# A change to a kernel

A Trainium2 kernel in raw Bass. Each change is traced through the code before it is run; then its result is given, and at the end why.

## The inputs

The reference program's inputs, by name, type and shape:

~~~text
x: float32 [8, 100, 512]
ctx_2048: float32 [8, 361, 512]
itok_BxS_0_1023: int32 [8, 100]
mask_BxS2_ik0: int32 [8, 361]
mask_BxS2_ff1: float32 [8, 361]
L0_xattn_W_kvc: float32 [512, 128]
L0_xattn_W_dq: float32 [512, 192]
L0_xattn_W_uq: float32 [192, 2048]
L0_xattn_W_qr: float32 [192, 1024]
L0_xattn_W_uk: float32 [128, 2048]
L0_xattn_W_kr: float32 [128, 64]
L0_xattn_W_uv: float32 [128, 2048]
L0_xattn_W_o: float32 [2048, 512]
L0_ffn_router_w: float32 [512, 8]
L0_ffn_gate_up_w: float32 [8, 512, 512]
L0_ffn_down_w: float32 [8, 256, 512]
L0_ffn_shared_gate_w: float32 [512, 256]
L0_ffn_shared_up_w: float32 [512, 256]
L0_ffn_shared_down_w: float32 [256, 512]
L1_xattn_Wq: float32 [512, 512]
L1_xattn_bq: float32 [512]
L1_xattn_Wk: float32 [512, 512]
L1_xattn_bk: float32 [512]
L1_xattn_Wv: float32 [512, 512]
L1_xattn_bv: float32 [512]
L1_xattn_Wo: float32 [512, 512]
L1_xattn_bo: float32 [512]
L1_xattn_ln_gamma: float32 [512]
L1_xattn_ln_beta: float32 [512]
L1_xattn_residual_scale: float32 []
L1_ffn_w1: float32 [2048, 512]
L1_ffn_w2: float32 [512, 2048]
L2_xattn_Wq: float32 [512, 512]
L2_xattn_bq: float32 [512]
L2_xattn_Wk: float32 [512, 512]
L2_xattn_bk: float32 [512]
L2_xattn_Wv: float32 [512, 512]
L2_xattn_bv: float32 [512]
L2_xattn_Wo: float32 [512, 512]
L2_xattn_bo: float32 [512]
L2_ffn_w_gate_up: float32 [4096, 512]
L2_ffn_w_down: float32 [512, 2048]
L3_xattn_Wq: float32 [512, 512]
L3_xattn_bq: float32 [512]
L3_xattn_Wk: float32 [512, 512]
L3_xattn_bk: float32 [512]
L3_xattn_Wv: float32 [512, 512]
L3_xattn_bv: float32 [512]
L3_xattn_Wqf: float32 [64, 32]
L3_xattn_Wkf: float32 [64, 32]
L3_xattn_Wo: float32 [512, 512]
L3_xattn_bo: float32 [512]
L3_ffn_topk_idx: int32 [2, 256, 4]
L3_ffn_topk_weight: float32 [2, 256, 4]
L3_ffn_gate_weight: float32 [16, 352, 512]
L3_ffn_up_weight: float32 [16, 352, 512]
L3_ffn_down_weight: float32 [16, 512, 352]
~~~

## The kernel

This version passes the check below. Parts that the changes do not touch are left out, as marked.

~~~python
from contextlib import ExitStack
import concourse.bass as bass
import numpy as np
from concourse import mybir
ALU = mybir.AluOpType
ACT = mybir.ActivationFunctionType
AX = mybir.AxisListType
F32 = mybir.dt.float32
F32R = mybir.dt.float32r
BF16 = mybir.dt.bfloat16
I32 = mybir.dt.int32
P = 128
D = 512
KD = D // P
B, S = 8, 100
T = B * S
HALF = T // 2
C = 361
# ... lines 19 to 59 left out
    def sb(self, ctx, name, shape, dt=F32):
        return ctx.enter_context(self.nc.sbuf_tensor(name, shape, dt))
def wait(engine, semaphore, value):
    if isinstance(value, int) and value <= 0:
        return
    engine.wait_ge(semaphore, value)
# ... lines 66 to 71 left out
        mm = pe.matmul(outs[i], weight_lo, moving[i][0], start=False, stop=last)
    return mm
class Norm:
    GROUP = 2
    def __init__(self, c, source, number, backs_before, splits_before, bank_of, batches=B):
        self.c, self.source, self.bank_of, self.batches = c, source, bank_of, batches
        self.before, self.groups_before = number * B, number * (B // self.GROUP)
# ... lines 79 to 100 left out
    def deviation(self, act, g):
        c, cut = self.c, slice(g * self.GROUP, (g + 1) * self.GROUP)
        act.wait_ge(c.sem("ln_moments"), self.before + (g + 1) * self.GROUP)
        act.activation(c.ln_std[0:S, cut], c.ln_moments[0:S, cut, 1], ACT.Sqrt, bias=c.eps[0:S, 0:1]).then_inc(
            c.sem("ln_std"), 1)
    def inverse(self, dve, g):
        c, cut = self.c, slice(g * self.GROUP, (g + 1) * self.GROUP)
        dve.wait_ge(c.sem("ln_std"), self.groups_before + g + 1)
        dve.reciprocal(c.ln_inverse[0:S, cut], c.ln_std[0:S, cut]).then_inc(c.sem("ln_inverse"), 1)
# ... lines 110 to 112 left out
    def normalise(self, act, b):
        c = self.c
        act.wait_ge(c.sem("ln_shift"), self.groups_before + b // self.GROUP + 1)
# ... lines 116 to 118 left out
        act.activation(self.row(b), self.bank(b)[0:S, :], ACT.Identity, bias=c.ln_shift[0:S, b:b + 1],
                       scale=c.ln_inverse[0:S, b:b + 1]).then_inc(c.sem("ln_rows"), 1)
# ... lines 121 to 210 left out
    def __init__(self, name, index, chunks, blocks, tokens, scale, slabs_at, experts=0):
        self.name, self.index, self.chunks, self.blocks = name, index, chunks, blocks
        self.tokens = tokens
        self.scale = scale
# ... lines 215 to 331 left out
def ffn_pe(c, pe, st):
# ... lines 333 to 335 left out
    def gate_up(chunk, q):
        if st.scale != "none":
# ... lines 338 to 340 left out
            for (a, b), out in zip(st.halves, st.views(c, 2)):
                pe.wait_ge(c.sem(st.name + "_ones"), 1)
                ones = st.ones[0:st.experts, :]
# ... lines 344 to 347 left out
        if isinstance(chunk, int) and chunk == 0 and st.scale == "none":
            start = 2
            for h, (a, b) in enumerate(st.halves):
                wait_for_input(c, pe, st, 4 * h + 4)
                for j in range(2):
                    pe.wait_ge(c.sem(st.name + "_gu_split"), j + 1)
                    for k in range(KD):
                        w = slice(k * P, (k + 1) * P)
# ... lines 356 to 362 left out
        for j in range(start, 2 * nb):
# ... lines 364 to 366 left out
            else:
                wait(pe, c.sem(st.name + up_read), chunk * nb + j // 2)
                if j == 1 and st.scale != "none":
                    pe.wait_ge(c.sem(st.name + "_scale_copied"), chunk + 1)
            outs = st.views(c, 0 if j % 2 == 0 else 2)
            for k in range(KD):
                w = slice(k * P, (k + 1) * P)
# ... lines 374 to 377 left out
    def last_unit(h, m):
# ... lines 379 to 381 left out
        for k in range(nb):
            tile = m * nb + k
            j, w = tile // 4, slice(tile % 4 * P, (tile % 4 + 1) * P)
# ... lines 385 to 387 left out
    def down(chunk, q):
# ... lines 389 to 396 left out
        for m in range(KD):
# ... lines 398 to 403 left out
            for k in range(nb):
                tile = m * nb + k
                j, w = tile // 4, slice(tile % 4 * P, (tile % 4 + 1) * P)
# ... lines 407 to 410 left out
    if st.scale != "none":
        wait_for_input(c, pe, st)
    ffn_schedule(pe, st, gate_up, down)
def ffn_act(c, act, st):
# ... lines 415 to 417 left out
    def gate_up(chunk, q):
        if st.scale != "none":
# ... lines 420 to 429 left out
        for j in range(nb):
# ... lines 431 to 433 left out
            if st.scale == "before":
# ... lines 435 to 437 left out
            else:
                first = 1 if st.scale != "none" else 0
# ... lines 440 to 458 left out
def ffn_row(c, dve, st, chunk, q):
# ... lines 460 to 462 left out
    if isinstance(chunk, int) and chunk == 0:
        dve.tensor_copy(st.ones[:, :], c.ones[0:e, :]).then_inc(c.sem(st.name + "_ones"), 1)
    column = (c.identity[0:e, chunk:chunk + 1] if isinstance(chunk, int)
              else c.identity[0:e, bass.DynSlice(chunk, 1)])
# ... lines 467 to 472 left out
def ffn_dve(c, dve, st):
    nb, n = st.blocks, st.tokens
    first = 1 if st.scale != "none" else 0
    silu_done = c.sem(st.name + ("_silu" if st.scale == "before" else "_g_read"))
    def gate_up(chunk, q):
        units = chunk * (2 * nb + first) + first
        def finish(j):
            b = (q * nb + j) % 2
            dve.wait_ge(silu_done, chunk * nb + j + 1)
            if st.scale == "none":
# ... lines 483 to 503 left out
        for j in range(nb):
            b = (q * nb + j) % 2
            if st.scale == "before":
# ... lines 507 to 538 left out
    if st.scale == "before":
# ... lines 540 to 543 left out
class RoutedFfn(Ffn):
# ... lines 545 to 548 left out
    def s(self, name):
        return self.c.sem(f"{self.name}_{name}")
# ... lines 551 to 571 left out
        (self.expert_ids, self.lane_ids, self.tile_ids, self.from_ids, self.from_none, self.before, self.sooner) = (self.constants[:, int(a):int(b)] for a, b in zip(at, at[1:]))
# ... lines 573 to 672 left out
    def pe_ranks(self, c, pe):
        g, e, bank = B, self.ROUTED, c.psum[0:S, 7, 0:(B + 1) * self.ROUTED]
# ... lines 675 to 678 left out
        for x in range(1, g):
            pe.matmul(bank[:, x * e:g * e], c.ones[0:S, 0:S], member[:, 0:(g - x) * e], start=False, stop=x == g - 1)
        pe.wait_ge(self.s("ranks"), 2)
        pe.matmul(bank[:, g * e:(g + 1) * e], c.ones[0:S, 0:S], self.totals[:, :], start=True, stop=True).then_inc(
# ... lines 683 to 691 left out
    def pe_shared(self, c, pe, h, j):
        a, b = self.halves[h]
        pe.wait_ge(self.s("gu_split"), j + 1)
        for k in range(KD):
            w = slice(k * P, (k + 1) * P)
# ... lines 697 to 714 left out
    def pe_turn_x(self, c, pe, t):
# ... lines 716 to 718 left out
        for k in range(KD):
            mm = pe.transpose(c.psum[:, 4, k * P:(k + 1) * P], self.x_rows[:, t % self.ROWS, k * P:(k + 1) * P],
                              c.identity[:, :])
        mm.then_inc(self.s("x_units"), 1)
    def pe_turn_h(self, c, pe, t):
        pe.wait_ge(self.s("h"), t + 1)
        wait(pe, self.s("h_turned"), t)
        for k in range(2):
            mm = pe.transpose(c.psum[:, 5, k * P:(k + 1) * P], self.h[:, t % 2, k * P:(k + 1) * P], c.identity[:, :])
# ... lines 728 to 738 left out
    def pe_shared_down(self, c, pe, u):
        h, m = u // KD, u % KD
        a, b = self.halves[h]
        for k in range(2):
            tile = m * 2 + k
            j, w = tile // 4, slice(tile % 4 * P, (tile % 4 + 1) * P)
# ... lines 745 to 747 left out
    def pe_sum(self, c, pe, u):
# ... lines 749 to 751 left out
        for b in range(4):
            mm = pe.transpose(c.psum[:, self.LAST_BANKS[u], b * S:(b + 1) * S],
                              self.sum[:, 4 * h + b, m * P:(m + 1) * P], c.identity[0:S, 0:S])
        mm.then_inc(self.s("dn_units"), 1)
    def pe(self, c, pe):
# ... lines 757 to 771 left out
        for b in range(B):
            mm = pe.transpose(c.psum[0:S, 3, b * self.ROUTED:(b + 1) * self.ROUTED],
                              self.logits_turned[:, b * S:(b + 1) * S], c.identity[0:self.ROUTED, 0:self.ROUTED])
# ... lines 775 to 788 left out
        before = None
# ... lines 790 to 808 left out
    def act(self, c, act):
# ... lines 810 to 818 left out
        for h, (a, b) in enumerate(self.halves):
# ... lines 820 to 837 left out
        def turned(t):
# ... lines 839 to 847 left out
        turned(0)
        for t in range(self.TILES):
            act.wait_ge(self.s("gate_up_units"), t + 1)
            wait(act, self.s("h"), t - 1)
            act.activation(self.silu[:, t % 2, :], c.psum[:, t % 2, 0:self.INNER], ACT.Silu,
                           scale=self.slot_weights[:, t:t + 1]).then_inc(self.s("silu"), 1)
            if t + 1 < self.TILES:
                turned(t + 1)
# ... lines 856 to 859 left out
    def dve_ranking(self, c, dve):
# ... lines 861 to 865 left out
        other = self.logits[:, :, :].unsqueeze(2).broadcast_to([S, B, e, e])
        mine = self.logits[:, :, :].unsqueeze(3).broadcast_to([S, B, e, e])
# ... lines 868 to 871 left out
        dve.tensor_tensor(self.equal, self.equal, self.sooner[0:S, :, :].unsqueeze(1).broadcast_to([S, B, e, e]),
# ... lines 873 to 886 left out
    def dve_places(self, c, dve):
        g, k, e, step = B, self.TOP, self.ROUTED, self.s("ranking")
        bank = c.psum[0:S, 7, 0:(B + 1) * self.ROUTED]
# ... lines 890 to 893 left out
        by_expert = lambda x: x[:, :, :].unsqueeze(2).broadcast_to([S, g, k, e])
# ... lines 895 to 899 left out
        dve.tensor_tensor(upto, self.expert_ids[0:S, :].unsqueeze(1).broadcast_to([S, e, e]),
                          self.expert_ids[0:S, :].unsqueeze(2).broadcast_to([S, e, e]), ALU.is_le).then_inc(step, 1)
# ... lines 902 to 913 left out
        dve.tensor_tensor(upto, upto, self.expert_tiles[:, :].unsqueeze(1).broadcast_to([S, e, e]), ALU.mult).then_inc(
# ... lines 915 to 922 left out
        dve.tensor_tensor(self.tile[:, :, :], self.tile[:, :, :], self.starts[:, :].unsqueeze(1).broadcast_to([S, g, e]),
# ... lines 924 to 931 left out
        dve.tensor_tensor(self.lane_hits, self.own_lane[:, :].unsqueeze(2).broadcast_to([S, n, P]),
                          self.lane_ids[0:S, :].unsqueeze(1).broadcast_to([S, n, P]), ALU.is_equal).then_inc(parts, 1)
        hits = self.tile_values[:, :, 0, :]
        dve.tensor_tensor(hits, self.own_tile[:, :].unsqueeze(2).broadcast_to([S, n, t]),
                          self.tile_ids[0:S, :].unsqueeze(1).broadcast_to([S, n, t]), ALU.is_equal).then_inc(step, 1)
        dve.wait_ge(step, 26)
        dve.tensor_tensor(self.tile_values[:, :, 1, :], hits, self.from_ids[0:S, :].unsqueeze(2).broadcast_to([S, n, t]),
                          ALU.mult).then_inc(parts, 1)
        dve.wait_ge(parts, 2)
        dve.tensor_tensor(hits, hits, self.own_weight[:, :].unsqueeze(2).broadcast_to([S, n, t]), ALU.mult).then_inc(
            parts, 1)
    def dve_tables(self, c, dve):
# ... lines 944 to 953 left out
        dve.tensor_tensor(over, self.ends[:, :].unsqueeze(1).broadcast_to([S, t, e]),
                          self.tile_ids[0:S, :].unsqueeze(2).broadcast_to([S, t, e]), ALU.is_le).then_inc(step, 1)
# ... lines 956 to 1001 left out
class ChosenFfn:
# ... lines 1003 to 1008 left out
    def __init__(self, name, index, chunks, blocks, tokens, scale, slabs_at, experts):
# ... lines 1010 to 1012 left out
    def s(self, name):
        return self.c.sem(f"{self.name}_{name}")
# ... lines 1015 to 1031 left out
        self.expert_ids, self.lane_ids, self.tile_ids, self.token_ids, self.beyond, self.earlier = (
            self.constants[:, int(a):int(b)] for a, b in zip(at, at[1:]))
# ... lines 1034 to 1062 left out
    def early_dve(self, c, dve):
# ... lines 1064 to 1067 left out
        dve.tensor_tensor(self.chosen[:, :, :], self.names_f[:, :].unsqueeze(2).broadcast_to([P, g * k, e]),
                          self.expert_ids.unsqueeze(1).broadcast_to([P, g * k, e]), ALU.is_equal).then_inc(step, 1)
# ... lines 1070 to 1072 left out
    def early_pe(self, c, pe):
        g, e, bank = self.groups, self.experts, c.psum[:, 7, :]
# ... lines 1075 to 1078 left out
        for x in range(1, g):
            pe.matmul(bank[:, x * e:g * e], c.ones[:, :], member[:, 0:(g - x) * e], start=False, stop=x == g - 1)
        for x in range(g):
            mm = pe.matmul(bank[:, g * e:(g + 1) * e], c.ones[:, :], member[:, x * e:(x + 1) * e], start=x == 0,
# ... lines 1083 to 1085 left out
        g, e, step, bank = self.groups, self.experts, c.sem("places"), c.psum[:, 7, :]
# ... lines 1087 to 1099 left out
    def early_places(self, c, dve):
        g, k, e, step = self.groups, self.NAMES, self.experts, c.sem("places")
        flat, tiles = self.products, self.PLACES
        def spread(x):
            return x[:, :].unsqueeze(1).broadcast_to([P, e, e])
        upto = flat.rearrange("p (a b) -> p a b", a=e)
        dve.tensor_tensor(upto, self.expert_ids.unsqueeze(1).broadcast_to([P, e, e]),
                          self.expert_ids.unsqueeze(2).broadcast_to([P, e, e]), ALU.is_le).then_inc(step, 1)
        dve.wait_ge(step, 9)
        dve.tensor_tensor(upto, upto, spread(self.expert_tiles), ALU.mult).then_inc(step, 1)
# ... lines 1110 to 1114 left out
        dve.tensor_tensor(self.tile[:, :, :], self.tile[:, :, :], self.starts[:, :].unsqueeze(1).broadcast_to([P, g, e]),
# ... lines 1116 to 1120 left out
        by_expert = lambda x: x[:, :, :].unsqueeze(2).broadcast_to([P, g, k, e])
# ... lines 1122 to 1129 left out
        dve.tensor_tensor(flat.rearrange("p (n e) -> p n e", e=e), self.chosen[:, :, :],
                          self.name_weights[:, :].unsqueeze(2).broadcast_to([P, g * k, e]), ALU.mult).then_inc(step, 1)
# ... lines 1132 to 1142 left out
        for x in range(1, k):
            same = flat[:, x * g * k:x * g * k + g * x].rearrange("p (g k) -> p g k", g=g)
            dve.tensor_tensor(same, named[:, :, x:x + 1].broadcast_to([P, g, x]), named[:, :, 0:x],
# ... lines 1146 to 1154 left out
    def early_hits(self, c, dve):
        g, k, step, tiles = self.groups, self.NAMES, c.sem("places"), self.PLACES
        n = g * k
        dve.tensor_tensor(self.lane_hits, self.own_lane[:, :].unsqueeze(2).broadcast_to([P, n, P]),
                          self.lane_ids.unsqueeze(1).broadcast_to([P, n, P]), ALU.is_equal).then_inc(c.sem("table_parts"), 1)
        hits, ids = self.tile_values[:, :, 0, :], self.tile_values[:, :, 1, :]
        dve.tensor_tensor(hits, self.own_tile[:, :].unsqueeze(2).broadcast_to([P, n, tiles]),
                          self.tile_ids.unsqueeze(1).broadcast_to([P, n, tiles]), ALU.is_equal).then_inc(step, 1)
        dve.wait_ge(step, 31)
        dve.tensor_tensor(hits, hits, self.counts_once[:, :].unsqueeze(2).broadcast_to([P, n, tiles]), ALU.mult).then_inc(
# ... lines 1165 to 1170 left out
        dve.tensor_tensor(hits, hits, self.own_weight[:, :].unsqueeze(2).broadcast_to([P, n, tiles]), ALU.mult).then_inc(
            c.sem("table_parts"), 1)
    def early_tables(self, c, dve):
        e, step, tiles = self.experts, c.sem("places"), self.PLACES
        dve.wait_ge(c.sem("table_units"), 1)
        bank = c.psum[:, 5, 0:2 * tiles]
# ... lines 1177 to 1184 left out
        dve.tensor_tensor(over, self.ends[:, :].unsqueeze(1).broadcast_to([P, tiles, e]),
                          self.tile_ids.unsqueeze(2).broadcast_to([P, tiles, e]), ALU.is_le).then_inc(step, 1)
# ... lines 1187 to 1270 left out
        q, bank = t % self.BUFFERS, 2 * (t % 2)
# ... lines 1272 to 1281 left out
    def pe_turn_x(self, c, pe, t):
# ... lines 1283 to 1285 left out
        for k in range(KD):
            mm = pe.transpose(c.psum[:, 4, k * P:(k + 1) * P], self.x_rows[:, t % self.ROWS, k * P:(k + 1) * P],
                              c.identity[:, :])
        mm.then_inc(self.s("x_units"), 1)
    def pe_turn_h(self, c, pe, t):
        pe.wait_ge(self.s("h"), t + 1)
        wait(pe, self.s("h_turned"), t)
        for k, (a, z) in enumerate(self.INNER_TILES):
            mm = pe.transpose(c.psum[0:z - a, 5, k * P:(k + 1) * P], self.h[:, t % 2, a:z], c.identity[:, :])
        mm.then_inc(self.s("h_units"), 1)
    def pe_down(self, c, pe, t):
# ... lines 1297 to 1300 left out
        for k, (a, z) in enumerate(self.INNER_TILES):
# ... lines 1302 to 1304 left out
    def pe(self, c, pe):
# ... lines 1306 to 1321 left out
        for m in range(KD):
            for g in range(self.groups):
                mm = pe.transpose(c.psum[:, m, g * P:(g + 1) * P], self.sum[:, g, m * P:(m + 1) * P], c.identity[:, :])
            mm.then_inc(self.s("sum_units"), 1)
    def act(self, c, act):
        act.wait_ge(c.sem("residual_ready"), self.index + 1)
        half_rows(self.norm, act, 1)
        def turned(t):
# ... lines 1330 to 1333 left out
        def out(t):
            act.wait_ge(self.s("d_units"), t + 1)
            wait(act, self.s("added_up"), 16 * (t - 1))
            act.activation(self.y[:, t % 2, :], c.psum[:, 6 + t % 2, :], ACT.Copy,
                           scale=self.slot_weights[:, t:t + 1]).then_inc(self.s("y"), 1)
        act.wait_ge(c.sem("tables"), 1)
        turned(0)
        for t in range(self.TILES):
# ... lines 1342 to 1344 left out
            if t + 1 < self.TILES:
                turned(t + 1)
# ... lines 1347 to 1368 left out
HEADS, HD = 16, 32
GROUP = P // HD
KEY_TILES = [(0, P), (P, 2 * P), (2 * P, C)]
def batches(engine, body, in_full=False):
# ... lines 1373 to 1383 left out
def tokens_of(b):
    return slice(b * S, (b + 1) * S) if isinstance(b, int) else bass.DynSlice(b * S, S)
class Attention:
# ... lines 1387 to 1392 left out
    SCALE = 1.0 / float(HD) ** 0.5
# ... lines 1394 to 1410 left out
            self.w_raw = c.sb(start, n + "_w_raw", [P, self.RAW, 512])
        self.own_buffers(c, own)
    def own_buffers(self, c, own):
        n = self.name
        self.qh_hi, self.qh_lo = (c.sb(own, n + x, [P, KD, S], F32R) for x in ("_qh_hi", "_qh_lo"))
# ... lines 1416 to 1422 stand in the diff
            "p (t n) -> p t n", t=3)
    def s(self, name):
        return self.c.sem(f"{self.name}_{name}")
    def raw(self, i):
        return self.w_raw[:, i % self.RAW, :] if i < 12 else self.out_raw[:, i % 2, :]
# ... lines 1428 to 1510 left out
    def pe_keys(self, pe, b, q, m):
# ... lines 1512 to 1523 left out
        for k in range(KD):
            w = slice(k * P, (k + 1) * P)
# ... lines 1526 to 1530 left out
    def pe_values(self, pe, b, q, m):
        c, (a, z) = self.c, KEY_TILES[m]
# ... lines 1533 to 1552 left out
    def dve_values(self, dve, b, q, m):
        a, z = KEY_TILES[m]
# ... lines 1555 to 1562 left out
    def pe_project(self, pe, units, freed, moving):
        c = self.c
        for m in range(KD):
# ... lines 1566 to 1568 left out
            for k in range(KD):
                w = slice(k * P, (k + 1) * P)
# ... lines 1571 to 1605 left out
    def pe_out_unit(self, c, pe, h, m):
        u, t = h * KD + m, slice(h * HALF, (h + 1) * HALF)
# ... lines 1608 to 1611 left out
        for k in range(KD):
            w = slice(k * P, (k + 1) * P)
# ... lines 1614 to 1618 left out
        pe.wait_ge(self.s("q_copied"), KD)
        self.pe_first_scores(c, pe)
        self.pe_values(pe, 0, 0, 1)
        self.pe_values(pe, 0, 0, 2)
    def pe_first_scores(self, c, pe):
        self.pe_scores(c, pe, 0, 0, 0)
    def pe_after_batches(self, c, pe):
        self.pe_output(c, pe, B - 1, (B - 1) % 2, KD - 1)
    def pe_outputs_ready(self, pe):
        pe.wait_ge(self.s("o_lo"), B * KD)
        pe.wait_ge(self.s("w_split"), 16)
    def pe_second_units(self, c, pe, n):
        pe.wait_ge(self.s("out_read"), KD)
        pe.wait_ge(self.s("o"), B * KD)
        half_turn(n, pe, 0)
# ... lines 1634 to 1719 left out
        self.dve_finish(c, dve)
        dve.nop().then_inc(c.sem("residual_ready"), 1)
    def dve_start(self, c, dve):
        self.dve_queries(c, dve, 0)
    def dve_finish(self, c, dve):
        self.dve_last_output(c, dve)
        self.dve_project(c, dve)
    def dve_last_output(self, c, dve):
        self.dve_output(c, dve, B - 1, KD - 1)
        self.dve_output_low(c, dve, B - 1, KD - 1)
    def dve_read_unit(self, c, dve, h, m):
        dve.wait_ge(self.s("out_units"), h * KD + m + 1)
        into = c.residual[:, m, h * HALF:(h + 1) * HALF]
        dve.scalar_tensor_tensor(into, c.psum[:, self.out_bank(h, m), 0:HALF], self.bias("bo", m), into,
                                 ALU.add, ALU.add).then_inc(self.s("out_read"), 1)
    def dve_project(self, c, dve):
# ... lines 1736 to 1744 left out
            n.low(dve, 3)
        else:
            tail_dve(dve, n, lambda h, m: self.dve_read_unit(c, dve, h, m))
        dve.wait_ge(self.s("out_read"), 2 * KD)
    def pe_batch(self, c, pe, b, q, more):
        for m in range(KD):
            i = b * 4 + m
            if m < 3:
                self.pe_scores(c, pe, b, q, m + 1)
            elif more:
                self.pe_scores(c, pe, b + 1, 1 - q, 0)
            if m:
                self.pe_output(c, pe, b, q, m - 1)
            elif not isinstance(b, int) or b:
                self.pe_output(c, pe, b - 1, 1 - q, KD - 1)
            if more:
                self.pe_keys(pe, b + 1, 1 - q, m)
            else:
# ... lines 1763 to 1769 stand in the diff
                if g % 2 == 0:
                    pe.wait_ge(self.s("exps"), i * GROUP + g + 2)
                for t, (a, z) in enumerate(KEY_TILES):
                    mm = pe.transpose(c.psum[0:z - a, 4 + t, g * S:(g + 1) * S], self.probs[:, m % 2, g, a:z],
                                      c.identity[0:S, 0:S])
            mm.then_inc(self.s("t_units"), 1)
            if more and m < 3:
# ... lines 1777 to 1795 stand in the diff
        if m == 0:
            pe.wait_ge(self.s("qh_hi"), b + 1)
            pe.wait_ge(self.s("qh_lo"), b + 1)
        pe.wait_ge(self.s("k_lo"), i + 1)
        wait(pe, self.s("exps"), i * GROUP)
        for n, (heads, keys) in enumerate(((self.qh_hi, self.k_hi), (self.qh_hi, self.k_lo), (self.qh_lo, self.k_hi))):
            for g in range(GROUP):
                rows = slice(g * HD, (g + 1) * HD)
                mm = pe.matmul(c.psum[0:S, g, 0:CP], heads[rows, m, :], keys[rows, q, m, :], start=n == 0, stop=n == 2)
        mm.then_inc(self.s("s_units"), 1)
    def act_exps(self, c, act, i, m, heads):
        act.wait_ge(self.s("shifts"), i * 2 + heads[0] // 2 + 1)
# ... lines 1808 to 1814 stand in the diff
    def dve_before_batches(self, c, dve):
# ... lines 1816 to 1822 stand in the diff
            i = b * 4 + m
            if m < 3 or more:
                self.act_exps(c, act, i + 1, m + 1, range(0, 2))
                self.act_exps(c, act, i + 1, m + 1, range(2, 4))
            if m:
# ... lines 1828 to 1837 left out
            act.activation(turned[:, 0:2, :], c.psum[:, 4:6, 0:GROUP * S], ACT.Copy).then_inc(self.s("turned_01"), 1)
# ... lines 1839 to 1844 left out
    def dve_maxima(self, c, dve, i, pair):
        heads = slice(2 * pair, 2 * pair + 2)
# ... lines 1847 to 1849 left out
        dve.wait_ge(self.s("maxima"), i * 2 + pair + 1)
        wait(dve, self.s("exps"), (i - 1) * GROUP + 2 * pair + 2)
        dve.tensor_scalar(self.shift[:, heads], self.highest[:, heads], -self.SCALE, None, ALU.mult).then_inc(
            self.s("shifts"), 1)
    def dve_batch(self, c, dve, b, q, more):
        turned = self.turned(c)
        for m in range(KD):
            i = b * 4 + m
            if m < 3 or more:
                self.dve_maxima(c, dve, i + 1, 0)
                self.dve_maxima(c, dve, i + 1, 1)
            if m:
                self.dve_output(c, dve, b, m - 1)
            elif not isinstance(b, int) or b:
                self.dve_output(c, dve, b - 1, KD - 1)
            if more:
# ... lines 1866 to 1870 left out
            n = KEY_TILES[2][1] - KEY_TILES[2][0]
            dve.wait_ge(self.s("t_units"), i + 1)
            wait(dve, self.s("pv_units"), i)
            dve.tensor_copy(turned[0:n, 2, :], c.psum[0:n, 6, 0:GROUP * S]).then_inc(self.s("turned_2"), 1)
            if m:
# ... lines 1876 to 1893 stand in the diff
        dve.tensor_tensor(c.xn_lo[:, m, tokens_of(b)], self.o[:, m % 2, :], c.xn_hi[:, m, tokens_of(b)],
                          ALU.subtract).then_inc(self.s("o_lo"), 1)
class BoundedAttention(Attention):
    BOUND = 50.0
    IN_FULL = True
# ... lines 1899 to 1904 left out
    def own_buffers(self, c, own):
        n = self.name
        self.qh_hi, self.qh_lo = (c.sb(own, n + x, [P, KD, S], F32R) for x in ("_qh_hi", "_qh_lo"))
        self.clipped = c.sb(own, n + "_clipped", [P, 3, GROUP * S])
        self.weights = c.sb(own, n + "_weights", [P, 2, S])
        self.o = c.sb(own, n + "_o", [P, 2, S])
        c.sb(own, n + "_rest_of_w_raw", [P, self.RAW * 512 - 2 * KD * S - 3 * GROUP * S - 4 * S])
# ... lines 1912 to 1928 left out
    def act_magnitude(self, c, act, b):
# ... lines 1930 to 1932 left out
        act.activation(self.piece[:, :], self.piece[:, :], ACT.Abs, accum_out=into).then_inc(self.s("magnitudes"), 1)
    def exps(self, c, m):
# ... lines 1935 to 1941 left out
    def pe_batch(self, c, pe, b, q, more):
        for m in range(KD):
# ... lines 1944 to 1958 left out
            pe.wait_ge(self.s("exps"), i * 3 + 3)
# ... lines 1960 to 1962 left out
            exps = self.exps(c, m)
            for x in range(2):
                for t, (a, z) in enumerate(KEY_TILES):
                    for g in range(GROUP):
                        head = slice((m * GROUP + g) * HD, (m * GROUP + g + 1) * HD)
                        at = m % 2 * 200 + x * S
                        mm = pe.matmul(c.psum[g * HD:(g + 1) * HD, 6, at:at + S],
                                       c.ones[0:z - a, 0:HD] if x else self.v[0:z - a, q, t, head],
                                       exps[0:z - a, t, g * S:(g + 1) * S], start=t == 0, stop=t == 2)
            mm.then_inc(self.s("pv_units"), 1)
    def pe_scores(self, c, pe, b, q, m):
# ... lines 1974 to 1979 left out
        for t, (a, z) in enumerate(KEY_TILES):
            for n, (keys, heads) in enumerate(((self.k_hi, self.qh_hi), (self.k_hi, self.qh_lo), (self.k_lo, self.qh_hi))):
                for g in range(GROUP):
                    rows = slice(g * HD, (g + 1) * HD)
# ... lines 1984 to 1986 left out
    def act_exps(self, c, act, b, m):
# ... lines 1988 to 1991 left out
        for t, (a, z) in enumerate(KEY_TILES):
            scale, shift = (x[0:z - a, t, b:b + 1] if isinstance(b, int) else x[0:z - a, t, bass.DynSlice(b, 1)]
                            for x in (self.key_scale, self.key_shift))
            act.activation(self.exps(c, m)[0:z - a, t, :], self.clipped[0:z - a, t, :], ACT.Exp, bias=shift,
                           scale=scale).then_inc(self.s("exps"), 1)
# ... lines 1997 to 2024 left out
    def dve_clip(self, c, dve, i, m):
        bound = self.BOUND / self.SCALE
        n = KEY_TILES[2][1] - KEY_TILES[2][0]
        dve.wait_ge(self.s("s_units"), i + 1)
        wait(dve, self.s("exps"), i * 3)
        for t in range(3):
            rows = P if t < 2 else n
            dve.tensor_scalar(self.clipped[0:rows, t, :].rearrange("p (g s) -> p g s", g=GROUP),
                              c.psum[0:rows, 0:GROUP, t * S:(t + 1) * S], -bound, bound,
                              ALU.max, ALU.min).then_inc(self.s("clipped"), 1)
    def dve_batch(self, c, dve, b, q, more):
# ... lines 2036 to 2039 left out
        for m in range(KD):
# ... lines 2041 to 2061 left out
            weighted, total = c.psum[:, 6, at:at + S], c.psum[:, 6, at + S:at + 2 * S]
            n, step = self.weights, self.s("norm_steps")
            dve.wait_ge(self.s("pv_units"), i + 1)
            dve.tensor_scalar(n[:, 0, :], total, self.EPS, None, ALU.mult).then_inc(step, 1)
            dve.wait_ge(step, i * 3 + 1)
            dve.tensor_tensor(n[:, 0, :], n[:, 0, :], total, ALU.add).then_inc(step, 1)
            dve.wait_ge(step, i * 3 + 2)
            dve.reciprocal(n[:, 1, :], n[:, 0, :]).then_inc(step, 1)
# ... lines 2070 to 2079 left out
    def dve_start(self, c, dve):
# ... lines 2081 to 2091 left out
        dve.tensor_scalar(self.key_scale[:, :, :], self.key_scale[:, :, :], self.SCALE, None, ALU.mult).then_inc(
# ... lines 2093 to 2129 left out
    def dve_finish(self, c, dve):
# ... lines 2131 to 2146 left out
        n.inverse(dve, 0)
# ... lines 2148 to 2150 left out
        n.inverse(dve, 1)
# ... lines 2152 to 2160 left out
        n.inverse(dve, 2)
# ... lines 2162 to 2165 left out
        n.inverse(dve, 3)
        self.bits.dve_whole(c, dve, 4)
        then.inverse(dve, 0)
        apply(1)
        dve.wait_ge(self.s("applied"), 2 * KD)
class LinearAttention(Attention):
# ... lines 2172 to 2250 left out
    def pe_key_features(self, c, pe, b, q, m):
# ... lines 2252 to 2254 left out
        for t, (a, z) in enumerate(KEY_TILES):
# ... lines 2256 to 2259 left out
    def pe_batch(self, c, pe, b, q, more):
        for m in range(KD):
# ... lines 2262 to 2276 left out
            for p in range(2):
                for t, (a, z) in enumerate(KEY_TILES):
# ... lines 2279 to 2294 left out
    def act_batch(self, c, act, b, q, more, two_more):
        for m in range(KD):
# ... lines 2297 to 2303 left out
            for x in range(2):
                for head in range(2):
                    rows = slice(head * 64, head * 64 + 64)
                    dst = self.sums(c, m, x)[rows, :].rearrange("f (p e) -> f p e", p=2)[:, :, head * 32:head * 32 + 32]
                    both = c.psum[rows, 3, 0:2 * self.WIDE].rearrange("f (p e) -> f p e", p=2)
                    src = both[:, :, 64:65].broadcast_to([64, 2, 32]) if x else both[:, :, head * 32:head * 32 + 32]
# ... lines 2310 to 2318 left out
    def dve_features(self, c, dve, b, m):
# ... lines 2320 to 2322 left out
        for t, (a, z) in enumerate(KEY_TILES):
# ... lines 2324 to 2341 left out
    def dve_output(self, c, dve, b, m):
        i, step, bank = b * 4 + m, self.s("norm_steps"), 4 + m % 2
# ... lines 2344 to 2346 left out
        dve.reciprocal(self.weights[:, 1, :], self.weights[:, 0, :]).then_inc(step, 1)
# ... lines 2348 to 2358 left out
class BitFfn:
# ... lines 2360 to 2367 left out
    def s(self, name):
        return self.c.sem(f"{self.name}_{name}")
    def buffers(self, c, own):
# ... lines 2371 to 2377 left out
        self.identity = c.sb(own, n + "_identity", [P, P], BF16)
# ... lines 2379 to 2412 left out
    def pe_total(self, c, pe):
        pe.wait_ge(self.s("sum"), 1)
        pe.matmul(c.psum[:, 7, 0:2], c.ones[:, :], c.bit_sum[:, :], start=True, stop=True).then_inc(self.s("total"), 1)
    def act_scaled(self, c, act, j):
        act.wait_ge(self.s("scale"), 1)
        act.wait_ge(self.s(f"raw{j}_landed"), 16)
        x = j // KD
        act.activation(self.raw[j][:, :], self.raw[j][:, :], ACT.Identity, bias=c.bit_round[:, 0:1],
                       scale=c.bit_scale[:, x:x + 1]).then_inc(self.s("scaled"), 1)
# ... lines 2422 to 2424 left out
    def dve_step(self, c, dve):
        dve.wait_ge(self.s("total"), 1)
# ... lines 2427 to 2429 left out
        dve.reciprocal(c.bit_scale[:, :], c.bit_step[:, :]).then_inc(self.s("scale"), 1)
# ... lines 2431 to 2436 left out
    def pe(self, c, pe):
# ... lines 2438 to 2441 left out
        def turn_x_whole(b):
            pe.wait_ge(self.s("identity"), 1)
# ... lines 2444 to 2446 left out
            for k in range(KD):
                mm = pe.transpose(bank[:, k * S:(k + 1) * S], self.x_whole[:, k * P:(k + 1) * P], self.identity[0:S, 0:S])
# ... lines 2449 to 2452 left out
        def body(i, before, now, after):
# ... lines 2454 to 2482 left out
            if now:
                if first_batch:
                    pe.wait_ge(c.sem("ln_rows"), self.norm.before + B)
                for part in range(2):
# ... lines 2487 to 2489 left out
                    for k in range(8):
                        at = (part * 8 + k) * P
                        mm = pe.transpose(bank[:, k * S:(k + 1) * S], self.inner_whole[:, at:at + P], self.identity[0:S, 0:S])
                    mm.then_inc(self.s("inner_whole_units"), 1)
            if before:
                pe.wait_ge(self.s("out"), i)
                for k in range(KD):
                    mm = pe.transpose(c.psum[:, 6, k * S:(k + 1) * S], self.out[:, k * P:(k + 1) * P], c.identity[0:S, 0:S])
                mm.then_inc(self.s("out_turned_units"), 1)
        self.schedule(pe, first, body)
    def act(self, c, act):
        act.wait_ge(c.sem("residual_ready"), self.index + 1)
        def turned(b):
# ... lines 2503 to 2506 left out
        def first():
            turned(0)
# ... lines 2509 to 2511 left out
        def body(i, before, now, after):
            if now:
                act.wait_ge(self.s("x_steps"), i + 1)
                wait(act, self.s("inner_whole"), i * 2)
                for n in range(self.CHUNKS):
                    act.wait_ge(self.s("inner_units"), i * self.CHUNKS + n + 1)
                    c.apart(act)
                    act.activation(self.inner[:, n * 512:(n + 1) * 512], c.psum[0:S, n, :], ACT.Relu,
                                   scale=self.one(self.x_step, i)).then_inc(self.s("inner"), 1)
# ... lines 2521 to 2524 left out
                act.activation(self.inner[:, self.INNER // 2:], self.inner[:, self.INNER // 2:], ACT.Identity,
                               bias=c.bit_round[0:S, 0:1], scale=self.one(self.h_scale, i)).then_inc(
                                   self.s("inner_scaled_by_act"), 1)
            if before:
# ... lines 2529 to 2531 left out
                act.activation(self.out[:, :], c.psum[0:S, 6, :], ACT.Copy, scale=self.one(self.h_step, i - 1)).then_inc(
                    self.s("out"), 1)
            if after:
                turned(i + 1)
# ... lines 2536 to 2545 left out
    def dve(self, c, dve):
        def scales(largest, scale, step, weight, b, step_sem, name):
# ... lines 2548 to 2550 left out
            dve.reciprocal(self.one(scale, b), self.one(largest, b)).then_inc(small, 1)
# ... lines 2552 to 2554 left out
            dve.tensor_scalar(self.one(scale, b), self.one(scale, b), self.LEVELS, None, ALU.mult).then_inc(small, 1)
# ... lines 2556 to 2571 left out
        def body(i, before, now, after):
# ... lines 2573 to 2576 left out
            if now:
# ... lines 2578 to 2587 left out
                for part, scaled in enumerate(("inner_scaled", "inner_scaled_by_act")):
                    cut = slice(part * self.INNER // 2, (part + 1) * self.INNER // 2)
# ... lines 2590 to 2597 left out
        def first():
            n = self.norm
            dve.tensor_copy(self.identity[:, :], c.identity[:, :]).then_inc(self.s("identity"), 1)
# ... lines 2601 to 2605 left out
            n.inverse(dve, 1)
# ... lines 2607 to 2611 left out
            n.inverse(dve, 2)
# ... lines 2613 to 2615 left out
            n.inverse(dve, 3)
# ... lines 2617 to 2622 left out
class LatentAttention:
    HEADS, DH, ROT = 16, 128, 64
    LOOKBACK, NEG = 8, 1e30
    SCALE = 1.0 / float(DH + ROT) ** 0.5
# ... lines 2627 to 2633 left out
    def s(self, name):
        return self.c.sem(f"{self.name}_{name}")
    def buffers(self, c, own):
# ... lines 2637 to 2670 left out
        self.lowest, self.total, self.inverse = (c.sb(own, n + x, [S, 4]) for x in ("_lowest", "_total", "_inverse"))
    def turned(self, c):
# ... lines 2673 to 2675 left out
    def q_latent_of(self, c, head):
        if isinstance(head, int):
            return c.xn[:, head, :] if head < 4 else self.q_latent[:, head - 4, :]
        return self.q_latent[:, bass.DynSlice(head - 4, 1), :].rearrange("p a t -> p (a t)")
# ... lines 2680 to 2687 left out
    def slab_landed(self, engine, n, j=0):
# ... lines 2689 to 2723 left out
    def pool(self, c, pool):
# ... lines 2725 to 2747 left out
        def last_step(j, q, more):
            for x in range(3):
                n, cols = self.LAST + x, slice(0, 512 if x else 2 * P)
# ... lines 2751 to 2797 left out
    def pe(self, c, pe):
# ... lines 2799 to 2802 left out
        def query_latent(m, h):
            pe.wait_ge(self.s("w_split"), m + 1)
            self.norm.wait_low(pe, 4 * h + 4)
            for k in range(KD):
                w = slice(k * P, (k + 1) * P)
# ... lines 2808 to 2821 left out
        def step(j, q, more):
            pe.wait_ge(self.s("w_split"), j * 3 + self.FIRST + 2)
            wait(pe, self.s("ql_copied"), j * 2 - 1)
            for x in range(2):
                uk = slice(2 * P, 3 * P)
                for k in range(2):
                    at = (x * 2 + k) * P
                    uq = slice(k * P, (k + 1) * P)
# ... lines 2830 to 2834 left out
            for x in range(2):
                for k in range(2):
                    w = slice((x * 2 + k) * P, (x * 2 + k + 1) * P)
# ... lines 2838 to 2843 left out
            for x in range(2):
                if x:
                    wait(pe, self.s("ql_copied"), j * 2)
                for k in range(2):
                    w = slice(k * P, (k + 1) * P)
# ... lines 2849 to 2866 left out
        def out(j, q, more):
# ... lines 2868 to 2874 left out
            for m in range(KD):
                wait(pe, self.s("added"), j * 4 + m - 1)
                for x in range(2):
                    w = slice(m * P, (m + 1) * P)
# ... lines 2879 to 2883 left out
        def last_unit(h, m):
            j, u = self.PAIRS - 1, h * KD + m
            pe.wait_ge(self.s("added"), j * 4 + max(u - 3, 0))
            for x in range(2):
                w = slice(m * P, (m + 1) * P)
# ... lines 2889 to 2896 left out
    def pe_fuse_output(self, c, pe, j, q):
        pe.wait_ge(self.s("w_split"), j * 3 + self.LAST + 3)
        uv_hi, uv_lo = (self.last_place(w, q, 0) for w in (self.w_hi, self.w_lo))
        for x in range(2):
            uv = slice(x * P, (x + 1) * P)
# ... lines 2902 to 2904 left out
    def pe_piece(self, c, pe, b, q, m):
        bank = c.psum[:, 7, 0:CP]
        if m == 0:
            wait(pe, self.s("l_turned"), b * 2)
            pe.wait_ge(self.s("ctx_split"), b + 1)
            for k in range(KD):
                w = slice(k * P, (k + 1) * P)
                mm = product(pe, [bank], self.w_hi[:, self.KVC, w], self.w_lo[:, self.KVC, w],
                             [(self.ctx_hi[:, k, :], self.ctx_lo[:, k, :])], k == 0, k == KD - 1)
        elif m < 3:
# ... lines 2915 to 2917 left out
            w = slice((m - 1) * P, m * P)
            mm = product(pe, [bank], self.w_hi[:, self.KR, w], self.w_lo[:, self.KR, w],
                         [(self.l_hi[:, q, :], self.l_lo[:, q, :])], True, True)
        else:
            pe.wait_ge(self.s("k_rotated"), b * 2 + 2)
            for t, (a, z) in enumerate(KEY_TILES):
                mm = pe.transpose(c.psum[0:z - a, 7, t * P:(t + 1) * P], self.latent[:, a:z], c.identity[:, :])
        mm.then_inc(self.s(f"piece{m}"), 1)
    def pe_scores(self, c, pe, b, q, m):
# ... lines 2927 to 2933 left out
        for pair in range(2):
            for g in (2 * pair, 2 * pair + 1):
                head = m * 4 + g
                product(pe, [c.psum[0:S, g, 0:CP]], self.ql_hi[:, head, :], self.ql_lo[:, head, :],
                        [(self.l_hi[:, q, :], self.l_lo[:, q, :])], True, False)
            j = m * 2 + pair
            for n, (heads, keys) in enumerate(((self.qr_hi, self.kr_hi), (self.qr_hi, self.kr_lo),
                                               (self.qr_lo, self.kr_hi))):
                for x in range(2):
                    rows = slice(x * self.ROT, (x + 1) * self.ROT)
# ... lines 2944 to 2946 left out
    def pe_batch(self, c, pe, b, q, more):
        turned = self.turned(c)
        for m in range(4):
# ... lines 2950 to 2953 left out
            for pair in range(2):
                pe.wait_ge(self.s("normalised"), i * 4 + 2 * pair + 2)
                for t, (a, z) in enumerate(KEY_TILES):
                    if pair == 0 and t == 2:
                        wait(pe, self.s("o_copied"), i)
                    for g in (2 * pair, 2 * pair + 1):
                        mm = pe.transpose(c.psum[0:z - a, 4 + t, g * S:(g + 1) * S], self.probs[:, g, a:z],
                                          c.identity[0:S, 0:S])
# ... lines 2962 to 2969 left out
            pe.wait_ge(self.s("turned_2"), i + 1)
# ... lines 2971 to 3060 left out
        bank = c.psum[:, 7, 0:CP]
# ... lines 3062 to 3093 left out
    def act_exps(self, c, act, i):
        for g in range(4):
            act.wait_ge(self.s("masked"), i * 4 + g + 1)
            act.activation(self.probs[:, g, :], self.probs[:, g, :], ACT.Exp, bias=self.lowest[:, g:g + 1],
                           scale=-1.0, accum_out=self.total[:, g:g + 1]).then_inc(self.s("exps"), 1)
    def act_batch(self, c, act, b, q, more, two_more):
        turned = self.turned(c)
        for m in range(4):
# ... lines 3102 to 3104 left out
            act.activation(turned[:, 0:2, :], c.psum[:, 4:6, 0:4 * S], ACT.Copy).then_inc(self.s("turned_01"), 1)
# ... lines 3106 to 3204 left out
        bank = c.psum[:, 7, 0:CP]
# ... lines 3206 to 3251 left out
    def dve_normalise(self, c, dve, i):
        for pair in range(2):
            heads = slice(2 * pair, 2 * pair + 2)
            dve.wait_ge(self.s("exps"), i * 4 + 2 * pair + 2)
            dve.reciprocal(self.inverse[:, heads], self.total[:, heads]).then_inc(self.s("inverses"), 1)
            dve.wait_ge(self.s("inverses"), i * 2 + pair + 1)
# ... lines 3258 to 3260 left out
    def dve_batch(self, c, dve, b, q, more):
        turned = self.turned(c)
        for m in range(4):
# ... lines 3264 to 3267 left out
            dve.tensor_copy(turned[0:n, 2, :], c.psum[0:n, 6, 0:4 * S]).then_inc(self.s("turned_2"), 1)
# ... lines 3269 to 3298 left out
        before = stages[n - 1] if n else None
# ... lines 3300 to 3317 left out
def program(nc, a, out, stages):
    with ExitStack() as ctx:
# ... lines 3320 to 3322 left out
        c.psum = ctx.enter_context(nc.psum_tensor("psum", [P, 8, 512], F32))
# ... lines 3324 to 3330 left out
        c.ones = c.sb(ctx, "ones", [P, P])
        c.identity = c.sb(ctx, "identity", [P, P])
# ... lines 3333 to 3354 left out
        def _(sp):
            for st in early:
                st.early_sync(c, sp)
            sp.dma_start(c.identity[:, :], a["identity"]).then_inc(c.sem("identity_landed"), 16)
# ... lines 3359 to 3400 left out
        def _(dve):
            dve.memset(c.ones[:, :], 1.0).then_inc(c.sem("constants"), 1)
# ... lines 3403 to 3462 left out
    earlier, sooner = np.zeros((P, S)), np.tril(np.ones((e, e)), -1)
# ... lines 3464 to 3484 left out
def attention_arrays(i, layer, name, more=()):
# ... lines 3486 to 3513 left out
def l0x_slabs(i):
# ... lines 3515 to 3522 left out
    head = lambda w, h: w[:, h * P:(h + 1) * P]
# ... lines 3524 to 3575 left out
~~~

## The check

Each version is built for the chip and then run in the instruction-level simulator with its race detector on. The run must end, and the outputs must be finite and agree with the reference within bounds. A version can fail by a data race, a semaphore race, a deadlock, NaN or inf, wrong values, a read of memory that it has not written, or a refusal by the build. The simulator fills memory that was never written with NaN and refuses most reads of bytes that still belong to an earlier tile.

## Change 1, to the kernel above

~~~diff
--- before.py
+++ after.py
@@ -1416,7 +1416,9 @@
         self.probs = c.sb(own, n + "_probs", [S, 2, GROUP, C])
         self.highest = c.sb(own, n + "_highest", [S, GROUP])
         self.shift = c.sb(own, n + "_shift", [S, GROUP])
-        self.inverse = c.sb(own, n + "_inverse", [P, S])
+        self.total, self.inverse = (c.sb(own, n + x, [S, 2, GROUP]) for x in ("_total", "_inverse"))
+        self.by_row = c.sb(own, n + "_by_row", [S, 2, P])
+        self.spread = c.sb(own, n + "_spread", [P, S])
         self.o = c.sb(own, n + "_o", [P, 2, S])
     def turned(self, c):
         return c.ln_squares[:, :, :].rearrange("p k t -> p (k t)")[:, 0:3 * GROUP * S].rearrange(
@@ -1763,7 +1765,6 @@
                 self.pe_early_unit(c, pe, m)
             wait(pe, self.s("turned_01"), i)
             wait(pe, self.s("turned_2"), i)
-            wait(pe, self.s("o"), i)
             if isinstance(b, int) and b == 0 and m == 0:
                 pe.wait_ge(self.s("v_added"), 3)
             for g in range(GROUP):
@@ -1777,19 +1778,19 @@
                 self.pe_values(pe, b + 1, 1 - q, m)
     def pe_output(self, c, pe, b, q, m):
         i, turned = b * 4 + m, self.turned(c)
+        wait(pe, self.s("o"), i)
+        pe.wait_ge(self.s("by_row"), i + 1)
+        pe.transpose(c.psum[:, 6, 400:400 + S], self.by_row[:, m % 2, :], c.identity[0:S, 0:S]).then_inc(
+            self.s("inverse_units"), 1)
         pe.wait_ge(self.s("turned_01"), i + 1)
         pe.wait_ge(self.s("turned_2"), i + 1)
         if m == 0:
             pe.wait_ge(self.s("v_added"), b * 3 + 3)
-        for x in range(2):
-            for t, (a, z) in enumerate(KEY_TILES):
-                for g in range(GROUP):
-                    head = slice((m * GROUP + g) * HD, (m * GROUP + g + 1) * HD)
-                    mm = pe.matmul(c.psum[g * HD:(g + 1) * HD, 4 + m % 2 if x else 6, 400:400 + S],
-                                   self.v[0:z - a, q, t, head] if x else c.ones[0:z - a, 0:HD],
-                                   turned[0:z - a, t, g * S:(g + 1) * S], start=t == 0, stop=t == 2)
-            if x == 0:
-                mm.then_inc(self.s("total_units"), 1)
+        for t, (a, z) in enumerate(KEY_TILES):
+            for g in range(GROUP):
+                head = slice((m * GROUP + g) * HD, (m * GROUP + g + 1) * HD)
+                mm = pe.matmul(c.psum[g * HD:(g + 1) * HD, 4 + m % 2, 400:400 + S], self.v[0:z - a, q, t, head],
+                               turned[0:z - a, t, g * S:(g + 1) * S], start=t == 0, stop=t == 2)
         mm.then_inc(self.s("pv_units"), 1)
     def pe_scores(self, c, pe, b, q, m):
         i = b * 4 + m
@@ -1808,7 +1809,7 @@
         wait(act, self.s("t_units"), i - 1)
         for g in heads:
             act.activation(self.probs[:, m % 2, g, :], c.psum[0:S, g, 0:C], ACT.Exp, bias=self.shift[:, g:g + 1],
-                           scale=self.SCALE).then_inc(self.s("exps"), 1)
+                           scale=self.SCALE, accum_out=self.total[:, m % 2, g:g + 1]).then_inc(self.s("exps"), 1)
     def act_before_batches(self, c, act):
         self.act_exps(c, act, 0, 0, range(0, 2))
         self.act_exps(c, act, 0, 0, range(2, 4))
@@ -1816,7 +1817,16 @@
         self.dve_maxima(c, dve, 0, 0)
         self.dve_maxima(c, dve, 0, 1)
         self.dve_values(dve, 0, 0, 1)
+        self.dve_inverse(dve, 0, 0)
         self.dve_values(dve, 0, 0, 2)
+    def dve_inverse(self, dve, i, m):
+        dve.wait_ge(self.s("exps"), (i + 1) * GROUP)
+        dve.reciprocal(self.inverse[:, m % 2, :], self.total[:, m % 2, :]).then_inc(self.s("inverses"), 1)
+        dve.wait_ge(self.s("inverses"), i + 1)
+        wait(dve, self.s("inverse_units"), i - 1)
+        dve.tensor_copy(self.by_row[:, m % 2, :].rearrange("p (g e) -> p g e", g=GROUP),
+                        self.inverse[:, m % 2, :].unsqueeze(2).broadcast_to([S, GROUP, HD])).then_inc(
+                            self.s("by_row"), 1)
     def act_batch(self, c, act, b, q, more, two_more):
         turned = self.turned(c)
         for m in range(KD):
@@ -1876,18 +1886,20 @@
                 self.dve_output_low(c, dve, b, m - 1)
             elif not isinstance(b, int) or b:
                 self.dve_output_low(c, dve, b - 1, KD - 1)
+            if m < 3 or more:
+                self.dve_inverse(dve, i + 1, m + 1)
             if more and m < 3:
                 self.dve_values(dve, b + 1, 1 - q, m)
     def dve_output(self, c, dve, b, m):
         i = b * 4 + m
-        dve.wait_ge(self.s("total_units"), i + 1)
+        dve.wait_ge(self.s("inverse_units"), i + 1)
         wait(dve, self.s("o"), i)
-        dve.reciprocal(self.inverse[:, :], c.psum[:, 6, 400:400 + S]).then_inc(self.s("inverses"), 1)
-        dve.wait_ge(self.s("inverses"), i + 1)
+        dve.tensor_copy(self.spread[:, :], c.psum[:, 6, 400:400 + S]).then_inc(self.s("spread"), 1)
+        dve.wait_ge(self.s("spread"), i + 1)
         dve.wait_ge(self.s("pv_units"), i + 1)
         wait(dve, self.s("o_hi"), i - 1)
         wait(dve, self.s("o_lo"), i - 1)
-        dve.tensor_tensor(self.o[:, m % 2, :], c.psum[:, 4 + m % 2, 400:400 + S], self.inverse[:, :], ALU.mult).then_inc(
+        dve.tensor_tensor(self.o[:, m % 2, :], c.psum[:, 4 + m % 2, 400:400 + S], self.spread[:, :], ALU.mult).then_inc(
             self.s("o"), 1)
     def dve_output_low(self, c, dve, b, m):
         dve.wait_ge(self.s("o_hi"), b * 4 + m + 1)
~~~

### Trace

1. Hunks in order.
- `own_buffers`: `inverse` [P, S] goes; new `total`, `inverse` [S, 2, 4], `by_row` [S, 2, 128], `spread` [128, 100].
- `pe_batch`: drops `wait(pe, self.s("o"), i)` ahead of the transposes into banks 4 to 6.
- `pe_output`: waits `o`, `by_row`; transposes `by_row` into bank 6, columns 400:500, incrementing `inverse_units`; the ones matmuls and `total_units` go; values still go to bank `4 + m % 2`, 400:500.
- `act_exps`: adds `accum_out=self.total[:, m % 2, g:g + 1]`.
- `dve_before_batches` and new `dve_inverse`: `total` to `inverse` to `by_row`; semaphores `exps`, `inverses`, `inverse_units`, `by_row`.
- `dve_batch`: calls `dve_inverse(i + 1, m + 1)`.
- `dve_output`: copies bank 6 into `spread` (semaphore `spread`), multiplies by `spread`.

2. Program order per step i = 4b + m. PE: scores(i+1), output(i-1), keys, waits `turned_01`, `turned_2` >= i, transposes T(i) into `c.psum[0:z - a, 4 + t, g * S:(g + 1) * S]`, `t_units`. DVE: maxima(i+1), `dve_output`(i-1), left-out lines 1866 to 1870, `turned_2` copy(i), `dve_output_low`(i-1), inverse(i+1), values. Slot parity `m % 2` equals i % 2 since KD = 4; m + 1 = 4 gives slot 0, matching i + 1 = 4.

3. The removed wait. Before, T(i) waited for `o >= i`, which means `dve_output`(i-1) had finished reading banks 6 and `4 + m % 2` at 400:500. The new wait sits in `pe_output`, where i is the output's own index. At batch step i the call is output(i-1), so the wait is `o >= i-1`: `dve_output`(i-2) done. The transposes of step i thus lose one count of protection.

4. First trip that matters, i = 1 (b = 0, m = 1). PE runs output(0): `wait(o, 0)` returns at once, `by_row >= 1`, transpose into bank 6 at 400:500, `inverse_units` = 1, values into bank 4 at 400:500, `pv_units` = 1. Then `pe_keys`(1, 1, 1), then `turned_01 >= 1` and `turned_2 >= 1`, both already required inside output(0). Then `exps >= 6` and `exps >= 8`, then T(1) writes banks 4, 5, 6 at columns 0:400. DVE at step 1 runs `dve_output`(0): on `inverse_units >= 1` it reads `c.psum[:, 6, 400:500]`, on `pv_units >= 1` it reads `c.psum[:, 4, 400:500]`. Does any wait of T(1) come after these reads?
- `turned_2 >= 1` is copy(0), issued in DVE step 0, before `dve_output`(0).
- `turned_01 >= 1` is the ACT copy of step 0.
- `exps >= 8` is exps(1), issued at the head of ACT step 0, needing `shifts` from maxima(1) of DVE step 0.
- `by_row >= 1` comes from `dve_before_batches`.
- scores(2) waits `k_lo >= 3` and `exps >= 8`. Keys of batch 0 precede the batch loop; for a middle trip, i = 5, `k_lo >= 7` is keys (1, 2), handled in DVE step 2.
None of these follows `dve_output`(i-1). The waits inside `pe_keys` are left out and are not guessed at. On the last batch `more` is false and `pe_early_unit` stands there instead, also left out.

5. Is disjoint columns in one bank enough? The Trainium skill, PSUM — Partial Sum Buffer, states that two engines on the same bank and quadrant collide even at disjoint columns, and that guards go by bank and quadrant, not address. T(1) writes bank 6 on partitions 0:105 (361 - 256) and bank 4 on 0:128; DVE reads both banks on 0:128. All four quadrants overlap. On the printed lines, PE writes T(i) to banks 4, 5, 6 unordered against the DVE reads of output(i-1), at every i from 1 to 31. The windows are close in time as well: DVE begins its bank 4 read when `pv_units` fires, and only the keys matmuls lie between that and T(i).

6. New transpose into bank 6 against the `turned_2` copy. In output(j) the transpose is placed before `pe.wait_ge(self.s("turned_2"), i + 1)`; the old ones matmuls to bank 6 came after it. For j = 0: PE finishes T(0), `t_units` = 1, DVE copy(0) reads `c.psum[0:n, 6, 0:400]`. PE goes through values(1, 0), scores(2), and then the bank 6 transpose, waiting only `by_row >= 1`, given before the loop. For j = 5: `by_row >= 6` comes from inverse(5) in DVE step 4, after copy(4) but before copy(5); `o >= 5` comes from `dve_output`(4), which in DVE step 5 precedes copy(5). So the write is unordered with copy(j) on bank 6, unless left-out waits in `pe_values` close it; at m = 3 `pe_values` is not called at all. A second bank conflict, met even earlier than step 4's.

7. Same bytes, bank 6 at 400:500. The transpose of output(j) overwrites what `dve_output`(j-1) copied; `wait(pe, o, j)` follows that copy through `spread`. Closed. Bank `4 + j % 2` at 400:500 was last read by output(j-2), covered by the same wait.

8. `total` slots. exps(i+2) overwrites slot i % 2, which reciprocal(i) reads. exps(i+2) waits on `shifts` from maxima(i+2) in DVE step i+1; reciprocal(i) ran in DVE step i-1 with `dve.wait_ge(inverses, i + 1)` after it, so completion is ordered. Read side: `exps >= (i + 1) * 4` covers all four heads. Whether `accum_out` starts from zero for each instruction the Trainium skill does not say; each `[S, 1]` column is named by one activation per step, and no printed line shows a fault here.

9. `inverse` and `by_row`. reciprocal(i+2) rewrites the slot the copy(i) read; PE waits `by_row >= i + 1` in output(i), DVE waits `inverse_units >= i + 1` in `dve_output`(i) at step i+1, ahead of inverse(i+2) in that same step. Ordered. `by_row` slot reuse: `inverse_units >= i - 1` is transpose(i-2). Correct count. `spread` rewrite waits `o >= i`.

10. Deadlock and counts. inverse(i+1) in DVE step i needs exps(i+1), which need `t_units >= i`, scores(i+1) and maxima(i+1), all earlier than it; PE needs `by_row >= i + 1` only in step i+1. inverse(0) before `dve_values`(0, 2): exps(0) need scores(0) and maxima only. `inverses` and `by_row` reach 32 (one before the loop, 31 inside), which output(31) needs. No cycle appears.

11. Values and legality. `by_row[s, g*32 + e]` = 1/total[s, g]; the [100, 128] transpose with `identity[0:S, 0:S]` gives [128, 100], partition g*32 + e, matching head g's rows of the values product. The fp32 transpose writes 4-byte elements; `tensor_tensor` has one PSUM input. SBUF growth is 32 + 32 + 1024 bytes per partition; the total cannot be formed from the printed lines, so a refusal for space stays a small risk.

12. Weighing. The arithmetic, counts and SBUF hand-offs hold. Two PSUM bank conflicts are open on the printed lines: the early bank 6 transpose against the `turned_2` copy (step 6), from the first output on, and T(i) against `dve_output`(i-1) after the removed `o` wait (steps 4, 5). Both touch disjoint columns, so the failure depends on the conflict being judged per bank, and left-out waits could narrow them. The forecast is a data race by PSUM bank conflict.

Verdict before the run: it fails with a data race (chance of passing: 30 in 100).

### Result

The version failed with a data race.

~~~text
PsumBankConflict: PSUM bank conflict (core 0): PE WRITE(psum) and the earlier DVE READ(psum) both use PSUM bank 6, partitions 0-31, and nothing orders them: the earlier instruction is DVE instruction #1540 and engine PE is only synchronized with DVE instructions through #1539.
Prior Instruction I-23494 : DVE TensorCopy wait:S[l2x_t_units]>=1 out=[dt.float32@ln_squares_set+800:[[3200, 105], [1, 400]]] in=[dt.float32@psum_set+3072:[[4096, 105], [1, 400]]]  update:S[l2x_turned_2]++1
Current Instruction I-11204 :  PE Matmult wait:S[l2x_by_row]>=1 out=[dt.float32@psum_set+3472:[[4096, 128], [1, 100]]] in=[dt.float32@identity_set:[[128, 100], [1, 100]], dt.float32@l2x_by_row_set:[[256, 100], [1, 128]]] start_tensor_calc=True stop_tensor_calc=True is_transpose=True tile_size=(128, 128) tile_position=(0, 0)  update:S[l2x_inverse_units]++1
~~~

## Trying a fix

Step 6 found it: PE's I-11204 writes bank 6 after `l2x_by_row` >= 1, unordered with I-23494, DVE #1540; PE has #1539. Both `turned` waits must precede that transpose. Steps 4 and 5 name the sibling: T(i) needs the dropped `o >= i`.

~~~diff
--- before.py
+++ after.py
@@ -1766,4 +1766,5 @@
             wait(pe, self.s("turned_01"), i)
             wait(pe, self.s("turned_2"), i)
+            wait(pe, self.s("o"), i)
             if isinstance(b, int) and b == 0 and m == 0:
                 pe.wait_ge(self.s("v_added"), 3)
@@ -1781,8 +1782,8 @@
         wait(pe, self.s("o"), i)
         pe.wait_ge(self.s("by_row"), i + 1)
+        pe.wait_ge(self.s("turned_01"), i + 1)
+        pe.wait_ge(self.s("turned_2"), i + 1)
         pe.transpose(c.psum[:, 6, 400:400 + S], self.by_row[:, m % 2, :], c.identity[0:S, 0:S]).then_inc(
             self.s("inverse_units"), 1)
-        pe.wait_ge(self.s("turned_01"), i + 1)
-        pe.wait_ge(self.s("turned_2"), i + 1)
         if m == 0:
             pe.wait_ge(self.s("v_added"), b * 3 + 3)
~~~

With `turned_2 >= i + 1` first, the transpose follows copy(i); with `o >= i`, T(i) follows both bank reads of `dve_output`(i-1). No cycle appears: in DVE step i, `dve_output`(i-1) precedes copy(i), and PE issues output(i-1) before T(i). The hand-offs of `total`, `inverse`, `by_row` and `spread` hold on printed lines. A conflict with a left-out line, or a further hidden fault, is the remaining risk; it is judged modest. Chance of passing: 85 in 100.

The patched version passed the check.

The run confirms that the two hunks together pass; neither was run alone, and the patched version was not run on a chip. The patch cures the fault. "Both `turned` waits must precede" is too strong: `turned_01` guards banks 4 and 5, so `turned_2` alone orders the transpose after the copy out of bank 6. That T(i) needs the restored `o` wait rests in part on left-out lines, those of `pe_keys` and `pe_early_unit`. `wait(pe, self.s("o"), i)` in `pe_output` is now redundant, since PE has waited for the same count before T(i).

## Why change 1 failed

Rule, from the message and the Trainium skill (PSUM — Partial Sum Buffer), which agree: two engines on one bank and quadrant must be ordered, even at disjoint columns.

In the original kernel the `c.ones` matmuls into this bank stood below `pe.wait_ge(self.s("turned_2"), i + 1)`, which protected them.

A chip would be harmed whenever the two accesses overlap in time: by that page, status 1004 and mostly wrong data for the reader. The chip case is not run.

The trace in hindsight. The forecast was right. Step 6 decided it, naming the reported pair at j = 0 and ranking it earliest.

The result settles that the left-out waits in `pe_values` do not close this conflict, that disjoint columns count as a conflict, and that the build found space. The patched version leaves `accum_out` as the change wrote it, so its pass settles step 8's doubt, for the simulator only.

Step 4's placing of the key work ("Keys of batch 0 precede the batch loop", "DVE step 2") and step 5's "every i from 1 to 31" rested partly on left-out lines. That conflict was not run alone: the patched version restores the `o` wait together with the other hunk.

To carry over. When an access to a PSUM bank is added or moved in raw Bass, even one to spare columns, check that waits order it against every other engine's reads and writes of the same bank and quadrant, not only against those of its own bytes and inputs.
